# A change to a kernel

A Trainium2 kernel in raw Bass. Each change is traced through the code before it is run; then its result is given, and at the end why.

## The kernel

This version passes the check below. Parts that the changes do not touch are left out, as marked.

~~~python
from contextlib import ExitStack
import concourse.bass as bass
from concourse import mybir
F32 = mybir.dt.float32
F32R = mybir.dt.float32r
F16 = mybir.dt.float16
BF16 = mybir.dt.bfloat16
ALU = mybir.AluOpType
ACT = mybir.ActivationFunctionType
AX = mybir.AxisListType.X
RMAX = bass.bass_isa.ReduceOp.max
P = 128
D = 256
DT = D // P
# ... lines 15 to 18 left out
INNER = HEADS * DH
ET = INNER // P
# ... lines 21 to 28 left out
EPS = 1e-5
QP = 127.0
MIN_RANGE = 1e-6
MAGIC = 12582912.0
# ... lines 33 to 46 left out
def left_out(k, jobs, *halves):
    before = jobs[:jobs.index(k)]
    return next((n for n, m in enumerate(reversed(before)) if runs(m, *halves)), len(before))
def steps(k, jobs, *halves):
    after = jobs[jobs.index(k) + 1:]
    return 1 + left_out(k, jobs, *halves) + (0 if any(runs(m, *halves) for m in after) else len(after))
def wait_apart(eng, sem, value):
    value = value if isinstance(value, int) else eng.to_reg(value)
    eng.wait_ge(sem, 1)
    eng.wait_ge(sem, value)
def split_products(pe, out, lhs, rhs, last=True, first=True):
# ... lines 58 to 60 left out
def prepare_weights(nc, dram, keep, psum):
    with ExitStack() as ctx:
        def sb(name, shape, dt=F32):
            return ctx.enter_context(nc.sbuf_tensor(name, shape, dt))
        def sem(name):
            return ctx.enter_context(nc.semaphore(name))
# ... lines 67 to 72 left out
        bias = {n: sb(f"b_{n}", [P, DT]) for n in ("bq", "bk", "bv")}
# ... lines 74 to 96 left out
        def _(sp):
            for n in ("Wq", "Wk", "Wv", "Wo"):
                sp.dma_start(attn_w[n][:], dram["attn_" + n].rearrange("(t p) e -> p t e", p=P)).then_inc(attn_loaded, 16)
            for n in ("Wq", "Wk", "Wv"):
                sp.dma_start(cross[n][:], dram["xattn_" + n].rearrange("(t p) d -> p t d", p=P)).then_inc(cross_loaded, 16)
            sp.dma_start(cross_o[:], dram["xattn_Wo"].rearrange("(t p) e -> p t e", p=P)).then_inc(cross_loaded, 16)
            sp.wait_ge(bias_loaded, 16 * 6)
# ... lines 104 to 119 left out
        def _(act):
            with nc.allow_non_contiguous_dma(reason="bias columns"):
                for n in ("bq", "bk", "bv"):
                    act.dma_start(bias[n][:], dram["attn_" + n].rearrange("(t p) -> p t", p=P)).then_inc(bias_loaded, 16)
# ... lines 124 to 209 left out
        def _(dve):
            dve.wait_ge(bias_loaded, 16 * 6)
            for n in ("bq", "bv"):
                dve.tensor_copy(bias_rows[n][:], bias[n][:].unsqueeze(2).to_broadcast([P, DT, P])).then_inc(rows_ready, 1)
# ... lines 214 to 218 left out
            def full(n):
                dve.wait_ge(job_full, n + 1)
                return bank_of(n)
            for k, n in enumerate(("Wq", "Wk", "Wv")):
                dve.tensor_copy(attn_t[n][:].rearrange("p t d -> p (t d)"), full(N_T + k)).then_inc(job_done, 1)
# ... lines 224 to 227 left out
            def lo_part(n, dst, src, hi):
                dve.wait_ge(job_hi, hi_count(n))
                dve.tensor_tensor(dst, src, hi.bitcast(F32), ALU.subtract).then_inc(job_done, 1)
# ... lines 231 to 239 left out
            dve.tensor_tensor(keep["fold_vo"][:, LO, :, D:D + 1], u, keep["fold_vo"][:, HI, :, D:D + 1].bitcast(F32),
                              ALU.subtract).then_inc(job_done, 1)
            bank = full(N_ROW)
            dve.tensor_tensor(keep["bo_row"][:], bank[:, 0:D], keep["bo_row"][:], ALU.add).then_inc(job_done, 1)
            def quantise(k, w):
                dve.wait_ge(abs_all, k + 1)
                dve.tensor_scalar(keep["w_scale"][:, k:k + 1], wmax[:, k:k + 1], MIN_RANGE, 1.0 / QP,
                                  ALU.max, ALU.mult).then_inc(scale_step, 1)
# ... lines 248 to 250 left out
                dve.tensor_scalar(w[:], w[:], winv[:, k:k + 1], MAGIC, ALU.mult, ALU.add).then_inc(quant_step, 1)
                dve.wait_ge(quant_step, k + 1)
                dve.tensor_scalar(w[:], w[:], MAGIC, None, ALU.subtract).then_inc(quantised, 1)
# ... lines 254 to 261 left out
            for g in range(4):
                n = N_CROSS + 12 + g
                w = keep["cross_Wo"]
                lo_part(n, w[:, LO, 2 * g:2 * g + 2, :], full(n).rearrange("p (t d) -> p t d", t=2),
                        w[:, HI, 2 * g:2 * g + 2, :])
            for kt in range(DT):
                for g in range(2):
                    dve.tensor_copy(keep["w1_q"][:, kt, 512 * g:512 * (g + 1)],
                                    full(N_FFN + 2 * kt + g)).then_inc(job_done, 1)
            for g in range(4):
                dve.tensor_copy(keep["w2_q"][:, 2 * g:2 * g + 2, :].rearrange("p t d -> p (t d)"),
                                full(N_FFN + 4 + g)).then_inc(job_done, 1)
def attentions(nc, dram, keep, psum, x2_dram):
    with ExitStack() as ctx:
        def sb(name, shape, dt=F32):
            return ctx.enter_context(nc.sbuf_tensor(name, shape, dt))
        def sem(name):
            return ctx.enter_context(nc.semaphore(name))
# ... lines 280 to 310 left out
        stats = sb("stats", [P, 2, 6])
        moments = sb("moments", [P, 2, 2])
        var_eps = sb("var_eps", [P, 2])
        rstd = sb("rstd", [P, 2])
# ... lines 315 to 319 left out
        q_t = sb("q_t", [P, 2, ET, 2 * P], F16)
        k_t = sb("k_t", [P, 2, ET, 2 * P], F16)
        q_stack = sb("q_stack", [P, 2, ET, 2 * P], F16)
        k_stack = sb("k_stack", [P, 2, 2, ET, 2 * P], F16)
# ... lines 324 to 332 left out
        heads_t = sb("heads_t", [P, 2, ET, P], F32R)
        x2 = sb("x2", [P, 2, D])
        fj_bank = lambda k: psum[:, k % 2, :]
        sc_bank = lambda q: psum[:, 2 + q % 2, :]
        et_bank = lambda q: psum[:, 4 + q % 2, :]
        bj_bank = lambda k: psum[:, 6 + k % 2, :]
# ... lines 339 to 365 left out
        def _(sp):
# ... lines 367 to 370 left out
            def stack_queries(i, n):
                wait_apart(sp, fj_free, fj(i, J_Q[n]) + FREE)
                for part in (HI, LO):
                    for parity in range(2):
                        sp.dma_start(q_stack[64 * part:64 * part + 64, parity, 2 * n:2 * n + 2],
                                     q_t[64 * parity:64 * parity + 64, part, 2 * n:2 * n + 2]).then_inc(q_stacked[n], 16)
            def body(i, front, back, ahead):
# ... lines 378 to 381 left out
                if ahead:
                    wait_apart(sp, xn_ready, i + 1)
                    wait_apart(sp, x_bias_ready, i + 1)
                    sp.dma_start(x_in[:], x_pairs[i + 1]).then_inc(x_loaded, 16)
                    wait_apart(sp, fj_full, fj(i, J_CTX))
                    sp.dma_start(ctx_in[:], ctx_pairs[i + 1]).then_inc(ctx_loaded, 16)
                if back:
                    for n in range(2, 4):
                        stack_queries(i, n)
                    if front:
                        wait_apart(sp, sc_free, quad(j, 3) + FREE)
                        sp.dma_start(mask[:, 0, :], mask_rows[i, 0]).then_inc(mask_loaded[0], 16)
                if front:
                    wait_apart(sp, fj_free, fj(i, J_K3) + FREE)
                    if back:
                        wait_apart(sp, sc_full, quad(j, 7))
                    for part in (HI, LO):
                        for parity in range(2):
                            for half in range(2):
                                sp.dma_start(k_stack[64 * half:64 * half + 64, part, parity],
                                             k_t[64 * parity:64 * parity + 64, part]).then_inc(k_stacked, 16)
                if back:
                    wait_apart(sp, bj_free, bj(j, "out0") + FREE)
                    sp.dma_start(x2_rows[j, 0], x2[:, 0, :]).then_inc(x2_free[0], 16)
                    if front:
                        wait_apart(sp, sc_free, quad(j, 7) + FREE)
                        sp.dma_start(mask[:, 1, :], mask_rows[i, 1]).then_inc(mask_loaded[1], 16)
                    wait_apart(sp, bj_free, bj(j, "out1") + FREE)
                    sp.dma_start(x2_rows[j, 1], x2[:, 1, :]).then_inc(x2_free[1], 16)
            sp.dma_start(x_in[:], x_pairs[0]).then_inc(x_loaded, 16)
            sp.dma_start(ctx_in[:], ctx_pairs[0]).then_inc(ctx_loaded, 16)
            for b in range(2):
                sp.dma_start(mask[:, b, :], mask_rows[0, b]).then_inc(mask_loaded[b], 16)
            body(0, True, False, True)
            with sp.Fori(1, PAIRS - 1) as i:
# ... lines 417 to 419 left out
            for b in range(2):
                wait_apart(sp, x2_free[b], 16 * (PAIRS + 1))
        @block.gpsimd
        def _(pool):
            def reciprocal_deviation(i, moments_done, mom, ve, eps_done, out, done):
                wait_apart(pool, moments_done, i + 1)
                pool.tensor_scalar(ve[:], mom[:, :, 1], EPS, None, ALU.add).then_inc(eps_done, 1)
                pool.wait_ge(eps_done, i + 1)
                pool.tensor_tensor(out[:], ve[:], keep["half"], ALU.pow).then_inc(done, 1)
            def body(i, front, back, ahead):
# ... lines 430 to 433 left out
                if front:
                    if not back:
                        pool.wait_ge(x_loaded, 16 * (i + 1))
                    for b in range(2):
                        op = pool.tensor_tensor(x_bias[:, b, :], x_in[:, b, :], keep["bo_row"][:], ALU.add)
                    op.then_inc(x_bias_ready, 1)
                if ahead:
                    reciprocal_deviation(i + 1, moments_x, moments, var_eps, eps_x, rstd, rstd_x)
# ... lines 442 to 445 left out
            with pool.Fori(1, PAIRS - 1) as i:
# ... lines 447 to 450 left out
        def _(pe):
            ident = keep["ident"][:]
            def body(i, front, back, ahead):
                j = i - 1
                def begin(k):
                    pe.wait_ge(fj_free, fj(i, k) - max(0, left_out(k, range(FJ), front, back, ahead) - 1))
                    return fj_bank(k)
                def done(mm, k):
                    mm.then_inc(fj_full, steps(k, range(FJ), front, back, ahead))
# ... lines 460 to 467 left out
                def project(k, out_tiles, w, src):
                    bank = begin(k)
                    for m, mt in enumerate(out_tiles):
                        for kt in range(DT):
                            mm = split_products(pe, bank[:, m * 2 * P:(m + 1) * 2 * P], hilo(w, kt, tile(mt)),
                                                hilo(src, kt), first=(kt == 0), last=(kt == DT - 1))
# ... lines 474 to 477 left out
                def x_transpose():
                    pe.wait_ge(xn_ready, i + 2)
                    transpose_pair(J_X, xn)
# ... lines 481 to 483 left out
                def fold_value(b):
                    bank = begin(J_V0 if b == 0 else J_V1)
                    for kt in range(DT):
                        mm = split_products(pe, bank[:, 0:FW], hilo(xn_t, kt, tok(b)), hilo(keep["fold_vo"], kt),
                                            first=(kt == 0), last=(kt == DT - 1))
                    done(mm, J_V0 if b == 0 else J_V1)
                def raw_scores():
                    evacuated(J_G)
                    bank = begin(J_RAW)
                    for b in range(2):
                        for kt in range(DT):
                            mm = split_products(pe, bank[:, b * 2 * P:(b + 1) * 2 * P], hilo(g_t, kt, tok(b)),
                                                hilo(xn_t, kt), first=(kt == 0), last=(kt == DT - 1))
# ... lines 497 to 499 left out
                def values(n):
                    k, b, half = J_VV[n], n // 2, n % 2
                    bank = begin(k)
                    for kt in range(DT):
                        mm = split_products(pe, bank, hilo(ctx_t, kt, tok(b)),
                                            hilo(keep["cross_Wv"], kt, slice(half * 512, half * 512 + 512)),
                                            first=(kt == 0), last=(kt == DT - 1))
# ... lines 507 to 564 left out
                def output(b):
                    pe.wait_ge(bj_free, bj(j, f"ct{2 * b + 1}") + FREE)
                    bank = back_begin(f"out{b}")
                    for kt in range(ET):
                        mm = split_products(pe, bank[:, 0:D], hilo(heads_t, kt), hilo(keep["cross_Wo"], kt),
                                            first=(kt == 0), last=(kt == ET - 1))
# ... lines 571 to 605 left out
                if ahead:
                    x_transpose()
# ... lines 608 to 612 left out
                if ahead:
# ... lines 614 to 635 left out
                if ahead:
# ... lines 637 to 639 left out
                if ahead:
# ... lines 641 to 645 left out
                if ahead:
# ... lines 647 to 655 left out
            with pe.Fori(1, PAIRS - 1) as i:
# ... lines 657 to 680 left out
        def _(act):
            def body(i, front, back, ahead):
                j = i - 1
                def hi(k):
# ... lines 685 to 689 left out
                    if k == J_G:
                        for t in range(DT):
                            op = act.activation(g_t[:, HI, t, :], fj_bank(k)[:, t * 2 * P:(t + 1) * 2 * P],
                                                ACT.Identity, bias=keep["g_bias"][:, t:t + 1])
# ... lines 694 to 696 left out
                    op.then_inc(fj_hi, steps(k, WITH_HI, front, back, ahead))
                def exponential(q):
                    act.wait_ge(scores_ready, quad(j, q))
                    for h in range(QUAD):
                        op = act.activation(expd[:, q % 2, h, :], scores[:, q % 2, h, :], ACT.Exp,
                                            bias=neg_max[:, q % 2, h:h + 1])
# ... lines 703 to 712 left out
                def self_softmax():
                    act.wait_ge(softmax_in, i + 1)
                    for b in range(2):
                        for k, (src, dst, scale) in enumerate(((win_in, win_e, 1.0), (sparse_in, sparse_e, 1.0),
                                                               (comp_in, comp_e, 1.0 / GROUP))):
                            op = act.activation(dst[:, b, :], src[:, b, :], ACT.Exp, bias=neg_maxes[:, b, k:k + 1],
                                                scale=scale, accum_out=sums[:, b, k:k + 1])
# ... lines 720 to 754 left out
                if ahead:
# ... lines 756 to 760 left out
                if ahead:
# ... lines 762 to 776 left out
                if ahead:
# ... lines 778 to 780 left out
                if ahead:
# ... lines 782 to 790 left out
            with act.Fori(1, PAIRS - 1) as i:
# ... lines 792 to 795 left out
        def _(dve):
# ... lines 797 to 807 left out
            def body(i, front, back, ahead):
                j = i - 1
                def lo(k):
                    dve.wait_ge(fj_hi, fj_his(i, k))
                    if k == J_G:
                        for t in range(DT):
                            op = dve.scalar_tensor_tensor(g_t[:, LO, t, :], fj_bank(k)[:, t * 2 * P:(t + 1) * 2 * P],
                                                          keep["g_bias"][:, t:t + 1], g_t[:, HI, t, :].bitcast(F32),
                                                          ALU.add, ALU.subtract)
                    else:
# ... lines 818 to 820 left out
                        if k in (J_V0, J_V1):
                            b = int(k == J_V1)
                            dve.tensor_scalar(row_rq[:, b:b + 1], fj_bank(k)[:, D:D + 1],
                                              keep["qk_bias"][:], None, ALU.add).then_inc(rq_ready, 1)
                        op = dve.tensor_tensor(hilo(dst, *at)[LO], src, hi, ALU.subtract)
                    op.then_inc(fj_free, steps(k, range(FJ), front, back, ahead))
                def statistics(n, src, st, stats_done, mom, moments_done):
                    if src is x1:
                        wait_apart(dve, fj_free, fj(n, J_AO) + FREE)
                    for b in range(2):
                        op = dve.bn_stats(st[:, b, :], src[:, b, :])
                    op.then_inc(stats_done, 1)
                    wait_apart(dve, stats_done, n + 1)
                    for b in range(2):
                        op = dve.bn_aggr(mom[:, b, :], st[:, b, :])
                    op.then_inc(moments_done, 1)
                def normalise(n, src, mom, rs, rstd_done, dst, done):
                    dve.wait_ge(rstd_done, n + 1)
                    for b in range(2):
                        op = dve.tensor_scalar(dst[:, b, :], src[:, b, :], mom[:, b, 0:1], rs[:, b:b + 1],
                                               ALU.subtract, ALU.mult)
                    op.then_inc(done, 1)
                def add_mask(q):
# ... lines 844 to 849 left out
                    for h in range(QUAD):
                        op = dve.tensor_tensor_reduce(scores[:, q % 2, h, :], sc_bank(q)[:, tile(h)], mask[:, b, :],
                                                      1.0, NEG, ALU.add, ALU.max, score_max[:, q % 2, h:h + 1])
                    op.then_inc(sc_free, 1)
                def negate_max(q):
                    dve.wait_ge(sc_free, quad(j, q) + FREE)
                    dve.tensor_scalar(neg_max[:, q % 2, :], score_max[:, q % 2, :], -1.0, None,
                                      ALU.mult).then_inc(scores_ready, 1)
# ... lines 858 to 860 left out
                def exp_lo(q):
                    dve.wait_ge(et_hi, quad(j, q))
                    dve.tensor_tensor(exp_t[:, q % 2, LO], et_bank(q).rearrange("p (h s) -> p h s", h=QUAD),
                                      exp_t[:, q % 2, HI], ALU.subtract).then_inc(et_free, 1)
# ... lines 865 to 869 left out
                def divide(q):
                    dve.wait_ge(den_ready, quad(j, q))
                    at = slice((q % 2) * QUAD * DH, (q % 2 + 1) * QUAD * DH)
                    dve.tensor_tensor(heads_out[:, (q // 2) % 2, at].rearrange("p (h d) -> p h d", d=DH),
                                      pv_view(q)[:, :, 0:DH], inv_den[:, q % 2, :].unsqueeze(2).to_broadcast([P, QUAD, DH]),
                                      ALU.mult).then_inc(bj_free, 1)
                def heads_lo(c):
                    dve.wait_ge(bj_hi, bj_his(j, c))
                    at = slice(4 * (c % 2), 4 * (c % 2) + 4)
                    dve.tensor_tensor(heads_t[:, LO, at, :], bj_bank(BACK.index(f"ct{c}")).rearrange("p (t s) -> p t s", t=4),
                                      heads_t[:, HI, at, :].bitcast(F32), ALU.subtract).then_inc(bj_free, 1)
                def raw_scores():
                    dve.wait_ge(rq_ready, i * 2 + 4)
                    dve.wait_ge(fj_full, fj(i, J_RAW))
                    for b in range(2):
                        at = b * 2 * P + b * P
                        op = dve.tensor_scalar(raw[:, b, :], fj_bank(J_RAW)[:, at:at + P], row_rq[:, b:b + 1],
                                               1.0 / 16.0, ALU.add, ALU.mult)
                    op.then_inc(fj_free, steps(J_RAW, range(FJ), front, back, ahead))
# ... lines 889 to 899 left out
                def window_and_compressed():
                    wait_apart(dve, fj_free, fj(i - 1, J_RAW) + FREE)
                    for b in range(2):
                        dve.tensor_tensor_reduce(win_in[:, b, :], raw[:, b, :], keep["causal"][:], 1.0, NEG,
                                                 ALU.add, ALU.max, maxes[:, b, 0:1])
                    dve.tensor_reduce(comp_in[:], raw[:].rearrange("p b (g f) -> p b g f", f=GROUP), AX,
                                      ALU.add).then_inc(comp_ready, 1)
                    dve.wait_ge(comp_ready, i + 1)
                    dve.tensor_reduce(maxes[:, :, 2], comp_in[:], AX, ALU.max)
                def sparse():
                    dve.wait_ge(top_out, i * 16 + 16)
                    dve.scalar_tensor_tensor(sparse_in[:], left[:], NEG, raw[:], ALU.is_equal,
                                             ALU.mult).then_inc(sparse_ready, 1)
                    dve.wait_ge(sparse_ready, i + 1)
                    dve.tensor_reduce(maxes[:, :, 1], sparse_in[:], AX, ALU.max).then_inc(max_ready, 1)
                    dve.wait_ge(max_ready, i + 1)
                    dve.tensor_tensor(neg_maxes[:], maxes[:], keep["negs"][:], ALU.mult).then_inc(softmax_in, 1)
                def mix():
# ... lines 918 to 920 left out
                    dve.tensor_tensor(weights[:], inv_sums[:], keep["third"][:], ALU.mult).then_inc(weights_ready, 1)
                    dve.wait_ge(weights_ready, i + 1)
                    for b in range(2):
                        dve.tensor_scalar(mix_a[:, b, :], win_e[:, b, :], weights[:, b, 0:1], None,
                                          ALU.mult).then_inc(mix_a_ready, 1)
                    for b in range(2):
                        dve.wait_ge(mix_a_ready, i * 2 + (b + 1))
                        dve.scalar_tensor_tensor(mix_b[:, b, :], sparse_e[:, b, :], weights[:, b, 1:2], mix_a[:, b, :],
                                                 ALU.mult, ALU.add).then_inc(mix_b_ready, 1)
                    for b in range(2):
                        dve.wait_ge(mix_b_ready, i * 2 + (b + 1))
                        dve.scalar_tensor_tensor(probs[:, b, :].rearrange("p (g f) -> p g f", f=GROUP),
                                                 comp_e[:, b, :].unsqueeze(2).to_broadcast([P, P // GROUP, GROUP]),
                                                 weights[:, b, 2:3], mix_b[:, b, :].rearrange("p (g f) -> p g f", f=GROUP),
                                                 ALU.mult, ALU.add).then_inc(probs_ready, 1)
                def first_residual():
# ... lines 937 to 941 left out
                    dve.tensor_tensor(x1[:].rearrange("p b d -> p (b d)"), fj_bank(J_AO),
                                      x_bias[:].rearrange("p b d -> p (b d)"), ALU.add).then_inc(fj_free, steps(J_AO, range(FJ), front, back, ahead))
                def second_residual(b):
# ... lines 945 to 948 left out
                    dve.tensor_tensor(x2[:, b, :], bj_bank(BACK.index(f"out{b}"))[:, 0:D],
                                      x1[:, 0, :] if b == 0 else x1_old[:], ALU.add).then_inc(bj_free, 1)
# ... lines 951 to 1003 left out
                if ahead:
                    dve.wait_ge(x_loaded, 16 * (i + 2))
                    statistics(i + 1, x_in, stats, stats_x, moments, moments_x)
# ... lines 1007 to 1009 left out
                if ahead:
                    normalise(i + 1, x_in, moments, rstd, rstd_x, xn, xn_ready)
# ... lines 1012 to 1016 left out
                if ahead:
# ... lines 1018 to 1024 left out
                if ahead:
# ... lines 1026 to 1043 left out
                    second_residual(0)
                if front:
                    first_residual()
                if back:
                    row_sums(6)
                if front:
                    statistics(i, x1, stats1, stats_x1, moments1, moments_x1)
                if back:
                    divide(6)
                    exp_lo(7)
                if ahead:
                    lo(J_V0)
                if back:
                    heads_lo(2)
                if ahead:
                    lo(J_V1)
                if back:
                    row_sums(7)
                if front:
                    normalise(i, x1, moments1, rstd1, rstd_x1, xn1, xn1_ready)
                if back:
                    divide(7)
                if front:
                    lo(J_VV2)
                if ahead:
                    raw_scores()
                if back:
                    heads_lo(3)
                if front:
                    lo(J_VV3)
                if back:
                    second_residual(1)
            body(-1, False, False, True)
            body(0, True, False, True)
            with dve.Fori(1, PAIRS - 1) as i:
                body(i, True, True, True)
            body(PAIRS - 1, True, True, False)
            body(PAIRS, False, True, False)
def feed_forward(nc, keep, psum, x2_dram, out_dram):
    with ExitStack() as ctx:
        def sb(name, shape, dt=F32):
            return ctx.enter_context(nc.sbuf_tensor(name, shape, dt))
        def sem(name):
            return ctx.enter_context(nc.semaphore(name))
# ... lines 1088 to 1102 stand in the diff
        scale = sb("act_scale", [P, 2])
        inv_scale = sb("inv_scale", [P, 2])
# ... lines 1105 to 1122 stand in the diff
        u_full, h_ready, h_seen = sem("u_full"), sem("h_ready"), sem("h_seen")
# ... lines 1124 to 1168 stand in the diff
                    pool.wait_ge(again_loaded[side], h * 16 + 16)
# ... lines 1170 to 1263 stand in the diff
                                  ALU.max, ALU.mult).then_inc(scale_step, 1)
                dve.wait_ge(scale_step, 2 * k + 1)
                dve.reciprocal(inv_scale[:, k:k + 1], scale[:, k:k + 1])
                dve.tensor_tensor(both[:, k:k + 1], scale[:, k:k + 1], keep["w_scale"][:, k:k + 1],
                                  ALU.mult).then_inc(scale_step, 1)
                dve.wait_ge(scale_step, 2 * k + 2)
# ... lines 1270 to 1326 stand in the diff
            return ctx.enter_context(nc.sbuf_tensor(name, shape, dt))
        x2_dram = nc.dram_tensor("x2_residual", (NB, P, D), F32, kind="Internal").ap()
        psum = ctx.enter_context(nc.psum_tensor("banks", [P, 8, 512], F32))
        keep = {
            "ident": sb("ident", [P, P]),
            "w1_q": sb("w1_q", [P, DT, INNER], BF16),
            "w2_q": sb("w2_q", [P, ET, D], BF16),
            "w_scale": sb("w_scale", [P, 2]),
            "b1_col": sb("b1_col", [P, ET]),
            "b2_row": sb("b2_row", [P, D]),
            "half4": sb("half4", [P, 4]),
        }
        keep["half"] = keep["half4"][:, 0:2]
        with ExitStack() as inner:
            def weight(name, shape, dt=F32):
                keep[name] = inner.enter_context(nc.sbuf_tensor(name, shape, dt))
            weight("causal", [P, P])
            weight("bo_row", [P, D])
            weight("g_bias", [P, DT])
            weight("qk_bias", [P, 1])
            weight("third", [P, 2, 3])
            weight("negs", [P, 2, 3])
            weight("fold_qk", [P, 2, DT, D], F32R)
            weight("fold_vo", [P, 2, DT, FW], F32R)
            for n in ("Wq", "Wk", "Wv"):
                weight("cross_" + n, [P, 2, DT, INNER], F32R)
            weight("cross_Wo", [P, 2, ET, D], F32R)
            prepare_weights(nc, dram, keep, psum)
            attentions(nc, dram, keep, psum, x2_dram)
        feed_forward(nc, keep, psum, x2_dram, out_dram)
NAMES = {"x": "x", "ctx_1024": "ctx", "fside_Bx1xSxS2_0": "mask"}
INS = ["x", "ctx_1024", "fside_Bx1xSxS2_0", "L0_attn_Wq", "L0_attn_bq", "L0_attn_Wk", "L0_attn_bk", "L0_attn_Wv",
       "L0_attn_bv", "L0_attn_Wo", "L0_attn_bo", "L0_xattn_Wq", "L0_xattn_Wk", "L0_xattn_Wv", "L0_xattn_Wo",
       "L0_ffn_w1", "L0_ffn_b1", "L0_ffn_w2", "L0_ffn_b2"]
def kernel(**inputs):
    import numpy as np
    import concourse.bacc as bacc
    from concourse.bass_utils import run_bass_kernel_spmd
    nc = bacc.Bacc("TRN2", target_bir_lowering=False, num_devices=1)
    arrays, dram = {}, {}
    for name in INS:
        a = np.ascontiguousarray(inputs[name])
        arrays[f"in_{name}_dram"] = a
        short = NAMES.get(name, name.removeprefix("L0_"))
# ... lines 1371 to 1375 left out
~~~

## The check

Each version is built for the chip and then run in the instruction-level simulator with its race detector on. The run must end, and the outputs must be finite and agree with the reference within bounds. A version can fail by a data race, a semaphore race, a deadlock, NaN or inf, wrong values, a read of memory that it has not written, or a refusal by the build. The simulator fills memory that was never written with NaN and refuses most reads of bytes that still belong to an earlier tile.

## Change 1, to the kernel above

~~~diff
--- before.py
+++ after.py
@@ -1088,15 +1088,18 @@
         GB = 4
         GROUPS = NB // GB
         TOK = GB * P
-        LAG = 3
-        LOAD = 4
+        LAG = 4
+        RING = 4
+        TURN = 4
         normed = sb("normed", [P, NB, D])
         xq_t = sb("xq_t", [P, DT, NB * P], BF16)
-        x_load = sb("x_load", [P, LOAD, D])
-        stats = sb("f_stats", [P, LOAD, 6])
-        moments = sb("f_moments", [P, LOAD, 2])
-        var_eps = sb("f_var_eps", [P, LOAD])
-        rstd = sb("f_rstd", [P, LOAD])
+        x_load = sb("x_load", [P, 2, GB, D])
+        stats = sb("f_stats", [P, 2, GB, 6])
+        moments = sb("f_moments", [P, 2, GB, 2])
+        var_eps = sb("f_var_eps", [P, GB])
+        rstd = sb("f_rstd", [P, 2, GB])
+        scaled_mean = sb("scaled_mean", [P, GB])
+        shift = sb("shift", [P, 2, GB])
         row_max = sb("row_max", [P, NB])
         tile_max = sb("tile_max", [P, GROUPS * ET])
         peak = sb("peak", [P, 4])
@@ -1105,18 +1108,19 @@
         both = sb("both_scales", [P, 2])
         b1_scaled = sb("b1_scaled", [P, ET])
         b2_scaled = sb("b2_scaled", [P, D])
-        rounded = sb("rounded", [P, GB, D])
-        xq = sb("xq", [P, GB, D], BF16)
-        start = sb("f_start", [P, 6])
+        rounded = sb("rounded", [P, 2, GB * D])
+        xq = sb("xq", [P, 2, GB * D], BF16)
+        start = sb("f_start", [P, 9])
         ident16 = sb("ident16", [P, P], BF16)
-        hidden = sb("hidden", [P, 2, TOK])
-        h_round = sb("h_round", [P, 2, TOK])
-        h_q = sb("h_q", [P, 4, TOK], BF16)
+        hidden = sb("hidden", [P, RING, TOK])
+        h_round = sb("h_round", [P, RING, TOK])
+        h_q = sb("h_q", [P, ET, TOK], BF16)
         x_again = sb("x_again", [P, 2, GB, D])
-        result = sb("result", [P, GB, D])
-        loaded, moments_done, stats_done, eps_done, rstd_done, max_done = (
-            sem(n) for n in ("f_loaded", "f_moments_done", "f_stats_done", "f_eps_done", "f_rstd_done", "f_max_done"))
-        norm_done = sem("f_norm_done")
+        result = sb("result", [P, 2, GB, D])
+        loaded = [sem("f_loaded0"), sem("f_loaded1")]
+        stats_done, moments_done, eps_done, rstd_done, mean_done, shift_done = (
+            sem(n) for n in ("f_stats_done", "f_moments_done", "f_eps_done", "f_rstd_done", "f_mean_done", "f_shift_done"))
+        norm_done, max_done = sem("f_norm_done"), sem("f_max_done")
         peak_own, peak_all, scale_step, scales_done = sem("peak_own"), sem("peak_all"), sem("f_scale_step"), sem("scales_done")
         xq_rounded, xq_ready, xt_full, xt_done = sem("xq_rounded"), sem("xq_ready"), sem("xt_full"), sem("xt_done")
         ident_done = sem("ident_done")
@@ -1124,45 +1128,63 @@
         u2_full, h2_ready, h2_rounded, hq_ready = sem("u2_full"), sem("h2_ready"), sem("h2_rounded"), sem("hq_ready")
         acc_step, acc_full, acc_free = sem("acc_step"), sem("acc_full"), sem("acc_free")
         again_loaded = [sem("again_loaded0"), sem("again_loaded1")]
-        bias_added, stored = sem("bias_added"), sem("stored")
+        bias_added = sem("bias_added")
+        stored = [sem("stored0"), sem("stored1")]
         x2_groups = x2_dram.rearrange("(g b) s d -> g s b d", b=GB)
         out_groups = out_dram.rearrange("(g b) s d -> g s b d", b=GB)
-        u_bank = lambda t: psum[:, t % 4, :]
+        u_bank = lambda t: psum[:, t % RING, :]
         xt_bank = psum[:, 4, :].bitcast(BF16)
         block = ctx.enter_context(nc.Block())
         @block.sync
         def _(sp):
-            def load(g):
-                sp.dma_start(x_load[:], x2_groups[g]).then_inc(loaded, 16)
-            load(0)
-            with sp.Fori(1, GROUPS) as g:
-                wait_apart(sp, norm_done, g)
-                load(g)
+            def load(g, side):
+                sp.dma_start(x_load[:, side], x2_groups[g]).then_inc(loaded[side], 16)
+            load(0, 0)
+            load(1, 1)
+            with sp.Fori(1, GROUPS // 2) as h:
+                for side in range(2):
+                    wait_apart(sp, norm_done, h * 2 + (side - 1))
+                    load(h * 2 + side, side)
             def reload(n, side):
                 sp.dma_start(x_again[:, side], x2_groups[n]).then_inc(again_loaded[side], 16)
             reload(0, 0)
             reload(1, 1)
-            def store(n):
+            def store(n, side):
                 wait_apart(sp, acc_free, GB * (n + 2))
-                sp.dma_start(out_groups[n], result[:]).then_inc(stored, 16)
+                sp.dma_start(out_groups[n], result[:, side]).then_inc(stored[side], 16)
             with sp.Fori(0, GROUPS // 2 - 1) as h:
                 for side in range(2):
-                    store(h * 2 + side)
+                    store(h * 2 + side, side)
                     reload(h * 2 + side + 2, side)
-            store(GROUPS - 2)
-            store(GROUPS - 1)
-            wait_apart(sp, stored, 16 * (GROUPS + 1))
+            for side in range(2):
+                store(GROUPS - 2 + side, side)
+            for side in range(2):
+                wait_apart(sp, stored[side], 16 * (GROUPS // 2 + 1))
         @block.gpsimd
         def _(pool):
-            with pool.Fori(0, GROUPS) as g:
-                wait_apart(pool, moments_done, g + 1)
-                pool.tensor_scalar(var_eps[:], moments[:, :, 1], EPS, None, ALU.add).then_inc(eps_done, 1)
-                pool.wait_ge(eps_done, g + 1)
-                pool.tensor_tensor(rstd[:], var_eps[:], keep["half4"][:], ALU.pow).then_inc(rstd_done, 1)
-            for k in range(2):
+            with pool.Fori(0, GROUPS // 2) as h:
+                for side in range(2):
+                    g = h * 2 + side
+                    wait_apart(pool, moments_done, g + 1)
+                    pool.tensor_scalar(var_eps[:], moments[:, side, :, 1], EPS, None, ALU.add).then_inc(eps_done, 1)
+                    pool.wait_ge(eps_done, g + 1)
+                    pool.tensor_tensor(rstd[:, side], var_eps[:], keep["half4"][:], ALU.pow).then_inc(rstd_done, 1)
+                    pool.wait_ge(rstd_done, g + 1)
+                    pool.tensor_tensor(scaled_mean[:], moments[:, side, :, 0], rstd[:, side], ALU.mult).then_inc(mean_done, 1)
+                    wait_apart(pool, mean_done, g + 1)
+                    pool.tensor_scalar(shift[:, side], scaled_mean[:], -1.0, None, ALU.mult).then_inc(shift_done, 1)
+            def largest(k):
                 pool.wait_ge(peak_own, k + 1)
                 pool.partition_all_reduce(peak[:, 2 * k + 1:2 * k + 2], peak[:, 2 * k:2 * k + 1], P,
                                           RMAX).then_inc(peak_all, 1)
+            largest(0)
+            with pool.Fori(0, GROUPS // 2) as h:
+                for side in range(2):
+                    g = h * 2 + side
+                    wait_apart(pool, xt_full, g + 1)
+                    wait_apart(pool, xq_rounded, g + 1)
+                    pool.tensor_scalar(xq[:, side], rounded[:, side], MAGIC, None, ALU.subtract).then_inc(xq_ready, 1)
+            largest(1)
             pool.wait_ge(scales_done, 2)
             with pool.Fori(0, GROUPS // 2) as h:
                 for side in range(2):
@@ -1170,94 +1192,116 @@
                     for b in range(GB):
                         op = pool.tensor_tensor(x_again[:, side, b, :], x_again[:, side, b, :], b2_scaled[:], ALU.add)
                     op.then_inc(bias_added, 1)
-        def hidden_tile(pe, g, t, full, ready):
+        def hidden_tile(pe, g, t, full):
             for kt in range(DT):
                 mm = pe.matmul(u_bank(t), keep["w1_q"][:, kt, t * P:(t + 1) * P], xq_t[:, kt, bass.ts(g, TOK)],
                                start=(kt == 0), stop=(kt == DT - 1))
             mm.then_inc(full, 1)
         @block.tensor
         def _(pe):
-            with pe.Fori(0, GROUPS) as g:
+            def x_transpose(g, side):
                 pe.wait_ge(xq_ready, g + 1)
-                pe.wait_ge(ident_done, 1)
+                pe.wait_ge(xt_done, g + 1)
                 for dt in range(DT):
                     for b in range(GB):
                         mm = pe.transpose(xt_bank[:, (dt * GB + b) * P:(dt * GB + b + 1) * P],
-                                          xq[:, b, dt * P:(dt + 1) * P], ident16[:])
+                                          xq[:, side, b * D + dt * P:b * D + (dt + 1) * P], ident16[:])
                 mm.then_inc(xt_full, 1)
-                pe.wait_ge(xt_done, g + 1)
+            def first_pass(g, side, ahead):
+                pe.wait_ge(xt_done, g + 2)
                 for t in range(ET):
                     pe.wait_ge(h_ready, g * ET + (t + 1))
-                    hidden_tile(pe, g, t, u_full, None)
-            def second_layer(n_tile, t, first, last):
+                    hidden_tile(pe, g, t, u_full)
+                    if t == 2 and ahead:
+                        x_transpose(g + 1, 1 - side)
+            pe.wait_ge(ident_done, 1)
+            x_transpose(0, 0)
+            with pe.Fori(0, GROUPS // 2 - 1) as h:
+                for side in range(2):
+                    first_pass(h * 2 + side, side, True)
+            first_pass(GROUPS - 2, 0, True)
+            first_pass(GROUPS - 1, 1, False)
+            def second_layer(g, n_tile, t):
                 pe.wait_ge(hq_ready, n_tile)
                 for b in range(GB):
-                    mm = pe.matmul(psum[:, 4 + b, 0:D], h_q[:, t % 4, b * P:(b + 1) * P], keep["w2_q"][:, t, :],
-                                   start=first, stop=last)
-                    if last:
+                    if t == 0:
+                        pe.wait_ge(acc_free, g * GB + (b + 1))
+                    mm = pe.matmul(psum[:, 4 + b, 0:D], h_q[:, t, b * P:(b + 1) * P], keep["w2_q"][:, t, :],
+                                   start=(t == 0), stop=(t == ET - 1))
+                    if t == ET - 1:
                         mm.then_inc(acc_full, 1)
-                if not last:
+                if t < ET - 1:
                     mm.then_inc(acc_step, 1)
             def group(g, before, now):
                 for t in range(ET):
                     if now:
                         pe.wait_ge(h2_ready, g * ET + (t + 1))
-                        hidden_tile(pe, g, t, u2_full, None)
-                    if t < LAG:
-                        if before:
-                            second_layer(g * ET + t - LAG + 1, ET - LAG + t, False, t == LAG - 1)
-                    elif now:
-                        if t == LAG:
-                            pe.wait_ge(acc_free, GB * (g + 1))
-                        second_layer(g * ET + t - LAG + 1, t - LAG, t == LAG, False)
-            pe.wait_ge(h_ready, GROUPS * ET + 4)
+                        hidden_tile(pe, g, t, u2_full)
+                    if t < LAG and before:
+                        second_layer(g - 1, g * ET + (t - LAG + 1), ET - LAG + t)
+                    if t >= LAG and now:
+                        second_layer(g, g * ET + (t - LAG + 1), t - LAG)
+            pe.wait_ge(h_ready, GROUPS * ET + RING)
             group(0, False, True)
             with pe.Fori(1, GROUPS) as g:
                 group(g, True, True)
             group(GROUPS, True, False)
         @block.scalar
         def _(act):
+            with act.Fori(0, GROUPS // 2) as h:
+                for side in range(2):
+                    g = h * 2 + side
+                    act.wait_ge(shift_done, g + 1)
+                    for b in range(GB):
+                        op = act.activation(normed[:, bass.ds(g * GB + b, 1), :].rearrange("p b d -> p (b d)"),
+                                            x_load[:, side, b, :], ACT.Identity,
+                                            bias=shift[:, side, b:b + 1], scale=rstd[:, side, b:b + 1])
+                    op.then_inc(norm_done, 1)
+            def gelus(full, used, ready):
+                with act.Fori(0, GROUPS // TURN) as turn:
+                    for n in range(TURN * ET):
+                        act.wait_ge(full, turn * (TURN * ET) + (n + 1))
+                        act.wait_ge(used, turn * (TURN * ET) + (n + 1))
+                        act.activation(hidden[:, n % RING, :], u_bank(n), ACT.Gelu, bias=b1_scaled[:, n % ET:n % ET + 1],
+                                       scale=both[:, 0:1]).then_inc(ready, 1)
             act.wait_ge(scales_done, 1)
-            with act.Fori(0, GROUPS) as g:
-                for t in range(ET):
-                    act.wait_ge(u_full, g * ET + (t + 1))
-                    act.wait_ge(h_seen, g * ET + (t + 1))
-                    act.activation(hidden[:, t % 2, :], u_bank(t), ACT.Gelu, bias=b1_scaled[:, t:t + 1],
-                                   scale=both[:, 0:1]).then_inc(h_ready, 1)
-            act.wait_ge(h_seen, GROUPS * ET + 2)
-            with act.Fori(0, GROUPS) as g:
-                for t in range(ET):
-                    act.wait_ge(u2_full, g * ET + (t + 1))
-                    act.wait_ge(h2_rounded, g * ET + (t + 1))
-                    act.activation(hidden[:, t % 2, :], u_bank(t), ACT.Gelu, bias=b1_scaled[:, t:t + 1],
-                                   scale=both[:, 0:1]).then_inc(h2_ready, 1)
+            gelus(u_full, h_seen, h_ready)
+            act.wait_ge(h_seen, GROUPS * ET + RING)
+            gelus(u2_full, h2_rounded, h2_ready)
         @block.vector
         def _(dve):
-            dve.memset(start[:, 0:1], 0.0).then_inc(h_ready, 4)
-            dve.memset(start[:, 1:2], 0.0).then_inc(h2_ready, 4)
-            dve.memset(start[:, 2:3], 0.0).then_inc(h_seen, 2)
-            dve.memset(start[:, 3:4], 0.0).then_inc(h2_rounded, 2)
+            dve.memset(start[:, 0:1], 0.0).then_inc(h_ready, RING)
+            dve.memset(start[:, 1:2], 0.0).then_inc(h2_ready, RING)
+            dve.memset(start[:, 2:3], 0.0).then_inc(h_seen, RING)
+            dve.memset(start[:, 3:4], 0.0).then_inc(h2_rounded, RING)
             dve.memset(start[:, 4:5], 0.0).then_inc(acc_free, GB)
-            dve.memset(start[:, 5:6], 0.0).then_inc(stored, 16)
+            for side in range(2):
+                dve.memset(start[:, 5 + side:6 + side], 0.0).then_inc(stored[side], 16)
+            dve.memset(start[:, 7:8], 0.0).then_inc(xt_full, 2)
+            dve.memset(start[:, 8:9], 0.0).then_inc(xt_done, 1)
             dve.tensor_copy(ident16[:], keep["ident"][:]).then_inc(ident_done, 1)
-            with dve.Fori(0, GROUPS) as g:
-                dve.wait_ge(loaded, g * 16 + 16)
-                for b in range(LOAD):
-                    op = dve.bn_stats(stats[:, b, :], x_load[:, b, :])
+            def token_moments(g, side, turn):
+                dve.wait_ge(loaded[side], turn * 16 + 16)
+                for b in range(GB):
+                    op = dve.bn_stats(stats[:, side, b, :], x_load[:, side, b, :])
                 op.then_inc(stats_done, 1)
                 wait_apart(dve, stats_done, g + 1)
-                for b in range(LOAD):
-                    op = dve.bn_aggr(moments[:, b, :], stats[:, b, :])
+                for b in range(GB):
+                    op = dve.bn_aggr(moments[:, side, b, :], stats[:, side, b, :])
                 op.then_inc(moments_done, 1)
-                dve.wait_ge(rstd_done, g + 1)
-                for b in range(LOAD):
-                    op = dve.tensor_scalar(normed[:, g * LOAD + b, :], x_load[:, b, :], moments[:, b, 0:1],
-                                           rstd[:, b:b + 1], ALU.subtract, ALU.mult)
-                op.then_inc(norm_done, 1)
+            def largest_normed(g):
                 dve.wait_ge(norm_done, g + 1)
-                dve.tensor_reduce(row_max[:, bass.ts(g, LOAD)], normed[:, bass.ts(g, LOAD), :], AX, ALU.max,
+                dve.tensor_reduce(row_max[:, bass.ts(g, GB)], normed[:, bass.ts(g, GB), :], AX, ALU.max,
                                   apply_absolute_value=True).then_inc(max_done, 1)
-            def activation_scale(k, maxima, weight):
+            token_moments(0, 0, 0)
+            token_moments(1, 1, 0)
+            with dve.Fori(1, GROUPS // 2) as h:
+                for side in range(2):
+                    largest_normed(h * 2 + (side - 2))
+                    token_moments(h * 2 + side, side, h)
+            largest_normed(GROUPS - 2)
+            largest_normed(GROUPS - 1)
+            def activation_scale(k, maxima):
                 dve.tensor_reduce(peak[:, 2 * k:2 * k + 1], maxima, AX, ALU.max).then_inc(peak_own, 1)
                 dve.wait_ge(peak_all, k + 1)
                 dve.tensor_scalar(scale[:, k:k + 1], peak[:, 2 * k + 1:2 * k + 2], MIN_RANGE, 1.0 / QP,
@@ -1270,57 +1314,69 @@
                 out, bias = ((b1_scaled, keep["b1_col"]), (b2_scaled, keep["b2_row"]))[k]
                 dve.tensor_scalar(out[:], bias[:], both[:, k:k + 1], None, ALU.mult).then_inc(scales_done, 1)
             dve.wait_ge(max_done, GROUPS)
-            activation_scale(0, row_max[:], 0)
-            with dve.Fori(0, GROUPS) as g:
-                dve.tensor_scalar(rounded[:], normed[:, bass.ts(g, GB), :], inv_scale[:, 0:1], MAGIC,
-                                  ALU.mult, ALU.add).then_inc(xq_rounded, 1)
-                dve.wait_ge(xq_rounded, g + 1)
-                dve.tensor_scalar(xq[:], rounded[:], MAGIC, None, ALU.subtract).then_inc(xq_ready, 1)
-                dve.wait_ge(xt_full, g + 1)
+            activation_scale(0, row_max[:])
+            def copy_x(g):
+                dve.wait_ge(xt_full, g + 3)
                 dve.tensor_copy(xq_t[:, :, bass.ts(g, TOK)],
                                 xt_bank.rearrange("p (t s) -> p t s", t=DT)).then_inc(xt_done, 1)
+            def round_x(g, side):
+                dve.tensor_scalar(rounded[:, side], normed[:, bass.ts(g, GB), :].rearrange("p b d -> p (b d)"),
+                                  inv_scale[:, 0:1], MAGIC, ALU.mult, ALU.add).then_inc(xq_rounded, 1)
+            def first_pass(g, side, ahead, further):
                 for t in range(ET):
-                    dve.wait_ge(h_ready, g * ET + (t + 1) + 4)
-                    dve.tensor_reduce(tile_max[:, bass.ds(g * ET + t, 1)], hidden[:, t % 2, :], AX, ALU.max,
+                    if t == 3 and further:
+                        round_x(g + 2, side)
+                    dve.wait_ge(h_ready, g * ET + (t + 1) + RING)
+                    dve.tensor_reduce(tile_max[:, bass.ds(g * ET + t, 1)], hidden[:, t % RING, :], AX, ALU.max,
                                       apply_absolute_value=True).then_inc(h_seen, 1)
-            dve.wait_ge(h_seen, GROUPS * ET + 2)
-            activation_scale(1, tile_max[:], 1)
-            def add_residual(n, side):
+                    if t == 2 and ahead:
+                        copy_x(g + 1)
+            round_x(0, 0)
+            round_x(1, 1)
+            copy_x(0)
+            with dve.Fori(0, GROUPS // 2 - 1) as h:
+                for side in range(2):
+                    first_pass(h * 2 + side, side, True, True)
+            first_pass(GROUPS - 2, 0, True, False)
+            first_pass(GROUPS - 1, 1, False, False)
+            dve.wait_ge(h_seen, GROUPS * ET + RING)
+            activation_scale(1, tile_max[:])
+            def add_residual(n, side, turn):
                 dve.wait_ge(bias_added, n + 1)
-                dve.wait_ge(stored, n * 16 + 16)
+                dve.wait_ge(stored[side], turn * 16 + 16)
                 for b in range(GB):
                     dve.wait_ge(acc_full, n * GB + (b + 1))
-                    dve.scalar_tensor_tensor(result[:, b, :], psum[:, 4 + b, 0:D], both[:, 1:2],
+                    dve.scalar_tensor_tensor(result[:, side, b, :], psum[:, 4 + b, 0:D], both[:, 1:2],
                                              x_again[:, side, b, :], ALU.mult, ALU.add).then_inc(acc_free, 1)
-            def group(g, side, before, now):
+            def round_up(g, t, before):
+                if before or t >= RING:
+                    dve.wait_ge(hq_ready, g * ET + (t + 1 - RING))
+                dve.wait_ge(h2_ready, g * ET + (t + 1) + RING)
+                dve.tensor_scalar(h_round[:, t % RING, :], hidden[:, t % RING, :], inv_scale[:, 1:2], MAGIC,
+                                  ALU.mult, ALU.add).then_inc(h2_rounded, 1)
+            def take_magic_off(g, t, before):
+                if before and t == ET - 1:
+                    dve.wait_ge(acc_full, g * GB)
+                elif before:
+                    dve.wait_ge(acc_step, (g - 1) * (ET - 1) + (t + 1))
+                dve.wait_ge(h2_rounded, g * ET + (t + 1) + RING)
+                dve.tensor_scalar(h_q[:, t, :], h_round[:, t % RING, :], MAGIC, None, ALU.subtract).then_inc(hq_ready, 1)
+            def group(g, side, turn, before, now, far=True):
                 for t in range(ET):
+                    if before and t == LAG:
+                        add_residual(g - 1, side, turn)
                     if now:
-                        dve.wait_ge(h2_ready, g * ET + (t + 1) + 4)
-                        dve.tensor_scalar(h_round[:, t % 2, :], hidden[:, t % 2, :], inv_scale[:, 1:2], MAGIC,
-                                          ALU.mult, ALU.add).then_inc(h2_rounded, 1)
-                        dve.wait_ge(h2_rounded, g * ET + (t + 1) + 2)
-                        step_wait(g, t)
-                        dve.tensor_scalar(h_q[:, t % 4, :], h_round[:, t % 2, :], MAGIC, None,
-                                          ALU.subtract).then_inc(hq_ready, 1)
-                    if before and t == LAG - 1:
-                        add_residual(g - 1, side)
-            def step_wait(g, t):
-                if isinstance(g, int) and g == 0 and t < 4:
-                    return
-                if t < 4:
-                    u = t + ET - 4
-                    if u == ET - 1:
-                        dve.wait_ge(acc_full, g * GB)
-                    else:
-                        dve.wait_ge(acc_step, (g - 1) * (ET - 1) + (u + 1))
-                else:
-                    dve.wait_ge(acc_step, g * (ET - 1) + (t - 4 + 1))
-            group(0, 0, False, True)
-            with dve.Fori(0, GROUPS // 2 - 1) as h:
-                for side in range(2):
-                    group(h * 2 + side + 1, side, True, True)
-            group(GROUPS - 1, 0, True, True)
-            group(GROUPS, 1, True, False)
+                        round_up(g, t, before)
+                        if t > 0:
+                            take_magic_off(g, t - 1, before)
+                    if before and t == 0:
+                        take_magic_off(g - 1, ET - 1, far)
+            group(0, 0, 0, False, True)
+            group(1, 0, 0, True, True, False)
+            with dve.Fori(1, GROUPS // 2) as h:
+                group(h * 2, 1, h - 1, True, True)
+                group(h * 2 + 1, 0, h, True, True)
+            group(GROUPS, 1, GROUPS // 2 - 1, True, False)
 def decoder_layer(nc, dram, out_dram):
     with ExitStack() as ctx:
         def sb(name, shape, dt=F32):
~~~

### Trace

1. The hunks, in order.
- Constants: LAG 3→4, RING=4, TURN=4. `x_load`, `stats`, `moments`, `rstd`, `rounded`, `xq` and `result` gain two sides; `hidden` and `h_round` get 4 slots, `h_q` 8; `scaled_mean` and `shift` are new; `f_start` has 9 columns.
- Semaphores: `loaded` and `stored` become pairs; `mean_done` and `shift_done` are new.
- sync: loads, stores and final waits go by side.
- gpsimd: shift = -mean*rstd is added, and the second half of x quantisation moves here.
- tensor: transposes run one group ahead; the second layer lags 4 tiles.
- scalar: normalisation arrives here; gelus loop by 32 tiles.
- vector: normalisation and the `xq` subtraction leave; the order of rounding and `h_q` writes changes.

2. Sizes. INNER is two 512 halves, so ET=8; TOK=512. Growth per partition: `x_load`, `rounded`, `hidden`, `h_round`, `h_q`, `result` 4 KiB each, `xq` 2 KiB, about 26 KiB. NB stands in left-out lines, so no total can be formed. `GROUPS // TURN` needs GROUPS to be a multiple of 4; that is also left out.

3. Loads. `wait_apart(sp, norm_done, h * 2 + (side - 1))`: h=1 side 0 loads group 2 after norm_done 1, side 1 loads group 3 after 2. Group g therefore replaces g-2. Could bn_stats(g-2) still be reading? Normalisation g-2 waits `shift_done`, which follows `moments_done`, so no. `loaded[side]` at turn h needs 16h+16, and the next DMA on that side starts only after that value was consumed; no two loads share a semaphore in flight.

4. Statistics. Does `moments[:, side]` get overwritten early? token_moments(2) follows largest_normed(0), which waits norm_done 1; that lies after shift(0), and so after the last reader on gpsimd, the multiply into `scaled_mean`. The same chain covers `rstd[:, side]` and `shift[:, side]`: gpsimd writes them for group 2 only after moments_done 3. In the last trip, h=GROUPS/2-1, the relation is the same.

`scaled_mean` has one side. Write(g+1) against the read by shift(g): both are gpsimd instructions on the same partitions. The Trainium skill's GPSIMD page says a core serves its own partitions and starts N+1 after finishing its share of N; the danger it names is a read of another core's partitions. In addition `pool.wait_ge(rstd_done, g + 1)` for the next group lies between, the completion of a later instruction. `var_eps` stands likewise, behind the rstd_done wait of group g itself.

5. Normalisation on scalar: `bias=shift[:, side, b:b + 1], scale=rstd[:, side, b:b + 1]`. ScalarE computes func(scale*in+bias), with [P,1] pointers allowed by the Trainium skill's ScalarE page, so x*rstd - mean*rstd results. The output is one 256-column row of `normed`. rstd is visible: gpsimd itself waited rstd_done before producing the shift. largest_normed covers 0..GROUPS-1: two per trip from h=1, then the last two.

6. x quantisation. `xt_full` starts at 2. gpsimd for g waits xt_full g+1: g=0 and 1 pass on the 2, g=2 needs 3, so transpose 0 is done and `xq[:, 0]` is free. Can the wait be met by the wrong increment? tensor's first increment needs xq_ready 1, which needs the gpsimd wait already passed, so the memset comes first. `rounded[:, side]`: round_x(2) at t=3 of first_pass(0) comes after copy_x(0), which waited xt_full 3, hence xq(0) was read out. round_x(3) comes after copy_x(1), issued at t=2 of first_pass(0). The subtraction yields integers up to about 127, exact in BF16. gpsimd touches only SBUF here.

7. Transposes. `pe.wait_ge(xt_done, g + 1)` with 1 at the start: transpose 1 needs copy 0. Bank 4 is thus never written while copied. first_pass(g) waits xt_done g+2, which is copy g. Is there a cycle? vector after tile 2 waits for transpose g+1, which tensor issues after tile 2; its xq(g+1) needs round_x(g+1), issued at t=3 of group g-1 or before the loop. No wait points forward. For GROUPS-2 `ahead` is true and `further` false; round_x(GROUPS-1) was issued in first_pass(GROUPS-3). That fits.

8. First-pass ring. Tile n waits h_ready n+1 with 4 at the start, so gelu n-4 released bank n%4. Gelu n waits h_seen n+1, so the reduction n-4 released the slot. The reduction waits n+5. In the 32-tile scalar body n%4 and n%8 agree with tensor's t because 32 is a multiple of 8. Final waits GROUPS*8+4 match on all three engines.

9. Second layer on tensor. At t=0, before: `second_layer(g - 1, g * ET - 3, 4)`: tile (g-1)*8+4 needs count g*8-3, equal. At t=3 tile 7 needs g*8. At t=4 tile (g,0) needs g*8+1. `acc_free` g*4+b+1: g=0 passes on 4; g=1 needs 5..8, one per bank, so a bank restarts only after its read. acc_step rises 7 per group, acc_full 4.

10. Writes of `h_q[:, t]`. Tile t<7 of group g waits acc_step (g-1)*7+t+1, exactly tile t of g-1. Tile 7 of group g waits acc_full g*4; it is called in group g+1 as `take_magic_off(g - 1, ET - 1, far)`. For group 1 far=False and g-1=0: no earlier content, right. For GROUPS it waits (GROUPS-1)*4, right. `h_round` slot n%4: hq_ready n-3 means subtraction n-4 is finished; at group 1 t=0 that is 5, and 7 are issued. The subtraction reads after h2_rounded n+5.

11. Deadlock in a middle group g. vector t=0: round (g,0), needing tensor's hidden tile 0; then `h_q` tile 7 of g-1. tensor t=0..2 consumes tiles 4..6, already written; at t=3 it needs that tile 7, available after vector t=0. vector t=1..3 needs hidden tiles 1..3, each issued before tensor's second-layer step of that t. vector t=4 runs add_residual(g-1), whose acc_full comes at tensor t=3. Only then does tensor t=4 need acc_free. No cycle. In the last group vector issues tile 7 at t=0 and the residual at t=4, with tensor running t=0..3.

12. Results. Residual n uses side n%2: group(1,0,0) is n=0; h=1 gives n=1 side 1 turn 0 and n=2 side 0 turn 1; last n=GROUPS-1, side 1, turn GROUPS/2-1. `stored[0]` at turn 1 needs 32: the memset's 16 and store 0. Store 2 waits acc_free 16, after residual 2 passed, so increments do not overlap. Final 16*(GROUPS/2+1) matches. `reload(n+2)` follows acc_free 4(n+2), after all reads of that side.

13. Remaining: `start` columns 5, 6, 7 and 8 are within 9; `step_wait` went with its caller; no old name remains in the printed lines.

14. No fault was found. The riskiest new access is gpsimd's overwrite of `xq[:, side]` against tensor's transposes, closed by `wait_apart(pool, xt_full, g + 1)` with its start of 2. What stays open is NB and GROUPS in left-out lines, for space and the multiple of 4. The forecast is a pass.

Verdict before the run: it passes the check (chance of passing: 85 in 100).

### Result

The version passed the check.

## Why change 1 passed

A near version failed with a data race:

~~~text
RaceCondition: Single-core race (core 0)
WRITE(h_round) without proper synchronization with prior op READ(h_round) which is DVE instruction #6439, but this WRITE is only synchronized with DVE instructions through #6437.
Prior Instruction I-5470 : DVE TensorScalarPtr wait:S[h2_rounded]>=5 out=[dt.bfloat16@h_q_set:[[4096, 128], [1, 512]]] in=[dt.float32@h_round_set:[[1024, 128], [1, 512]], 12582912] op0=AluOpType.subtract reverse0=False op1=AluOpType.bypass reverse1=False apply_transpose=False is_tensor_scalar_addr=False is_scalar_tensor_tensor=False is_tensor_tensor_scan=False negate_second_output=False  update:S[hq_ready]++1
[cut]
~~~

From that version to this one:

~~~diff
--- before.py
+++ after.py
@@ -1114,5 +1114,5 @@
         ident16 = sb("ident16", [P, P], BF16)
         hidden = sb("hidden", [P, RING, TOK])
-        h_round = sb("h_round", [P, 2, TOK])
+        h_round = sb("h_round", [P, RING, TOK])
         h_q = sb("h_q", [P, ET, TOK], BF16)
         x_again = sb("x_again", [P, 2, GB, D])
@@ -1349,7 +1349,9 @@
                     dve.scalar_tensor_tensor(result[:, side, b, :], psum[:, 4 + b, 0:D], both[:, 1:2],
                                              x_again[:, side, b, :], ALU.mult, ALU.add).then_inc(acc_free, 1)
-            def round_up(g, t):
+            def round_up(g, t, before):
+                if before or t >= RING:
+                    dve.wait_ge(hq_ready, g * ET + (t + 1 - RING))
                 dve.wait_ge(h2_ready, g * ET + (t + 1) + RING)
-                dve.tensor_scalar(h_round[:, t % 2, :], hidden[:, t % RING, :], inv_scale[:, 1:2], MAGIC,
+                dve.tensor_scalar(h_round[:, t % RING, :], hidden[:, t % RING, :], inv_scale[:, 1:2], MAGIC,
                                   ALU.mult, ALU.add).then_inc(h2_rounded, 1)
             def take_magic_off(g, t, before):
@@ -1359,5 +1361,5 @@
                     dve.wait_ge(acc_step, (g - 1) * (ET - 1) + (t + 1))
                 dve.wait_ge(h2_rounded, g * ET + (t + 1) + RING)
-                dve.tensor_scalar(h_q[:, t, :], h_round[:, t % 2, :], MAGIC, None, ALU.subtract).then_inc(hq_ready, 1)
+                dve.tensor_scalar(h_q[:, t, :], h_round[:, t % RING, :], MAGIC, None, ALU.subtract).then_inc(hq_ready, 1)
             def group(g, side, turn, before, now, far=True):
                 for t in range(ET):
@@ -1365,5 +1367,5 @@
                         add_residual(g - 1, side, turn)
                     if now:
-                        round_up(g, t)
+                        round_up(g, t, before)
                         if t > 0:
                             take_magic_off(g, t - 1, before)
~~~

The easiest break is reuse of an `h_round` slot. Vector issues round n, then subtraction n-1. With two slots, round n overwrites what subtraction n-2 reads, and that subtraction is, except where `add_residual` stands between at `t == LAG`, the instruction issued just before it.

The near version's message shows this. The prior read waits `S[h2_rounded]>=5`, which is `take_magic_off(0, 0)`, DVE #6439. The write is likely `round_up(0, 2)`, ordered only through #6437. Its `h2_ready` wait tells it nothing about #6439.

Here slots repeat every `RING`, four tiles, and `dve.wait_ge(hq_ready, g * ET + (t + 1 - RING))` asks for n-3 subtractions, so subtraction n-4 is complete. By then n-1 have been issued, so the wait cannot block for ever. Tiles 0 to 3 of group 0 write fresh slots and skip it.

The kernel before the change also used `t % 2`. There, subtraction t+1 waited for round t+1, issued after subtraction t, before round t+2 was issued.

The deciding rule comes from the message: queue order on Vector does not order a write after an earlier read. The Trainium skill's VectorE page measures only the read-after-write form. The chip was not run.

The trace in hindsight. The forecast was right. No step that the forecast rests on proves false. Step 14 is wrong to place GROUPS in left-out lines: the diff prints `GROUPS = NB // GB`, and only NB is left out. Step 10 decided it: `h_round` slot n%4 with "hq_ready n-3 means subtraction n-4 is finished". Recounted at group 1, t=0, the wait is 8+0+1-4=5, with subtractions 0 to 6 issued, so seven, as written. Step 14 named `xq[:, side]` as the riskiest access, while the near version broke at `h_round`, already closed in step 10. Step 2 left space and the multiple of 4 open because the value of NB, and with it that of GROUPS, is not printed; the pass settles both for build and simulator.

To carry over. When a round-and-subtract pair on one Vector queue is staggered by a tile, find for each slot's overwrite the semaphore wait that proves its last reader complete. Check that the wait proves complete that reader or a later compute instruction of that queue, not only an older instruction.
